# A change to a kernel

A Trainium2 kernel in Tile. Each change is traced through the code before it is run; then its result is given, and at the end why.

## The inputs

From the reference program:

~~~python
kernel_name = 'mk_adj_preln_d1_adj_256_c98efe'
def setup_inputs(seed: int = 0):
    np.random.seed(seed)
    _w = jnp.asarray
    def _rec_inputs():
        import jax
        import jax.numpy as jnp
        _gk = jax.random.key(seed)
        x = 7.22e-05 + 1 * jax.random.normal(jax.random.fold_in(_gk, 1), (32, 512, 256), jnp.float32)
        _w = (1.0 + jnp.arange(512, dtype=jnp.float32)) ** -0.5
        _w = _w / _w.mean()
        _pij = jnp.clip(0.0625 * _w[:, None] * _w[None, :], 0.0, 1.0)
        _a = jax.random.uniform(jax.random.fold_in(_gk, 2), (32, 512, 512)) < _pij
        _a = jnp.logical_or(_a, jnp.swapaxes(_a, -1, -2))
        _a = jnp.logical_or(_a, jnp.eye(512, dtype=bool))
        _af = _a.astype(jnp.float32)
        adj = _af
        return x, adj
    x, adj = _rec_inputs()
    def _L0_gnn_setup():
        import jax, jax.numpy as jnp
        import numpy as np
        from jax import lax
        DIM = 256
        EPS = 1e-05
        def _bn(h, g, b, m, v):
            scale = g / jnp.sqrt(v + EPS)
            return h * scale[None, :, None] + (b - m * scale)[None, :, None]
        def _conv1d(h, w, pad):
            return lax.conv_general_dilated(h, w, window_strides=(1,), padding=[(pad, pad)], dimension_numbers=('NCH', 'OIH', 'NCH'))
        key = jax.random.key(seed)
        ks = jax.random.split(key, 16)
        bs, n, d = (16, 2048, DIM)
        s = 0.05
        return {'x': jax.random.normal(ks[0], (bs, n, d), jnp.float32), 'mask': jnp.ones((bs, n, n), jnp.float32), 'w_se': jax.random.normal(ks[1], (3, d), jnp.float32) * s, 'b_se': jnp.zeros((3,), jnp.float32), 'conv1_w': jax.random.normal(ks[2], (d, d, 1), jnp.float32) * s, 'bn1_g': jnp.ones((d,), jnp.float32), 'bn1_b': jnp.zeros((d,), jnp.float32), 'bn1_m': jnp.zeros((d,), jnp.float32), 'bn1_v': jnp.ones((d,), jnp.float32), 'conv2_w': jax.random.normal(ks[3], (d, d, 17), jnp.float32) * s, 'bn2_g': jnp.ones((d,), jnp.float32), 'bn2_b': jnp.zeros((d,), jnp.float32), 'bn2_m': jnp.zeros((d,), jnp.float32), 'bn2_v': jnp.ones((d,), jnp.float32), 'w_msg': jax.random.normal(ks[4], (d, d), jnp.float32) * s, 'b_msg': jnp.zeros((d,), jnp.float32), 'w_ih': jax.random.normal(ks[5], (3 * d, 2 * d), jnp.float32) * s, 'b_ih': jnp.zeros((3 * d,), jnp.float32), 'w_hh': jax.random.normal(ks[6], (3 * d, d), jnp.float32) * s, 'b_hh': jnp.zeros((3 * d,), jnp.float32)}
    _L0_gnn_all = _L0_gnn_setup()
    _L0_gnn_in = {k: v for k, v in _L0_gnn_all.items() if k in ('w_se', 'b_se', 'conv1_w', 'bn1_g', 'bn1_b', 'bn1_m', 'bn1_v', 'conv2_w', 'bn2_g', 'bn2_b', 'bn2_m', 'bn2_v', 'w_msg', 'b_msg', 'w_ih', 'b_ih', 'w_hh', 'b_hh', )}
    del _L0_gnn_all
    return {
        "x": x,
        "adj": adj,
        "L0_gnn_w_se": _L0_gnn_in["w_se"],
        "L0_gnn_b_se": _L0_gnn_in["b_se"],
        "L0_gnn_conv1_w": _L0_gnn_in["conv1_w"],
        "L0_gnn_bn1_g": _L0_gnn_in["bn1_g"],
        "L0_gnn_bn1_b": _L0_gnn_in["bn1_b"],
        "L0_gnn_bn1_m": _L0_gnn_in["bn1_m"],
        "L0_gnn_bn1_v": _L0_gnn_in["bn1_v"],
        "L0_gnn_conv2_w": _L0_gnn_in["conv2_w"],
        "L0_gnn_bn2_g": _L0_gnn_in["bn2_g"],
        "L0_gnn_bn2_b": _L0_gnn_in["bn2_b"],
        "L0_gnn_bn2_m": _L0_gnn_in["bn2_m"],
        "L0_gnn_bn2_v": _L0_gnn_in["bn2_v"],
        "L0_gnn_w_msg": _L0_gnn_in["w_msg"],
        "L0_gnn_b_msg": _L0_gnn_in["b_msg"],
        "L0_gnn_w_ih": _L0_gnn_in["w_ih"],
        "L0_gnn_b_ih": _L0_gnn_in["b_ih"],
        "L0_gnn_w_hh": _L0_gnn_in["w_hh"],
        "L0_gnn_b_hh": _L0_gnn_in["b_hh"],
    }
~~~

## The kernel

This version passes the check below. Parts that the changes do not touch are left out, as marked.

~~~python
from contextlib import ExitStack
import concourse.bass as bass
import concourse.tile as tile
from concourse import mybir
from concourse.masks import make_identity
from concourse._compat import with_exitstack
F32 = mybir.dt.float32
BF16 = mybir.dt.bfloat16
AF = mybir.ActivationFunctionType
ALU = mybir.AluOpType
PSUM = bass.MemoryType.PSUM
P = 128
EPS = 1e-5
# ... lines 14 to 16 left out
    ("bn1_g", 2), ("bn2_g", 2), ("bn1_b", 2), ("bn2_b", 2),
    ("bn1_m", 2), ("bn2_m", 2), ("bn1_v", 2), ("bn2_v", 2),
    ("b_ih", 6), ("b_hh", 6),
]
_COL = {}
_NCOL = 0
for _n, _w in _VECS:
    _COL[_n] = _NCOL
    _NCOL += _w
from itertools import islice
# ... lines 27 to 33 stand in the diff
TURNED = 8
LEAD = 9
LONE = 6
HALF = 256
ORDER = (3, 0, 4, 2, 1)
GSCALE = (0.5, -0.5, -1.0 / 6.0, 1.0 / 6.0, 1.0)
@with_exitstack
def kernel_body(
    ctx: ExitStack,
# ... lines 43 to 55 left out
):
    nc = tc.nc
    B, N, D = x.shape
    NT = N // P
    ND = D // P
    NH, NZ, RV = ND * UG, 2 * ND * UG, ND * (UG + 1)
    def sizes(g):
        nu = STARTS[g + 1] - STARTS[g]
# ... lines 64 to 79 left out
    def met(name, r):
        for k, end in MADE.get(name, {}).items():
# ... lines 82 to 85 left out
    def done(*tiles):
        at = 0.0
        for a in tiles:
            for k, end in met(a.tensor.name, region(a)):
                if k[4]:
                    at = max(at, end + HAND)
        return at
    def after(who, outs, ins):
        at = 0.0
        for a in ins:
            for k, end in met(a.tensor.name, region(a)):
                if k[4]:
                    at = max(at, end if k[5] == who else end + HAND)
        for a in outs:
            at = max(at, BORN.get(a.tensor.name, 0.0))
            for k, end in met(a.tensor.name, region(a)):
                if k[5] != who:
                    at = max(at, end + HAND)
        return at
    def note(who, outs, ins, end):
        for a in ins:
            MADE.setdefault(a.tensor.name, {})[(*region(a), False, who)] = end
        for a in outs:
            r, known = region(a), MADE.setdefault(a.tensor.name, {})
            for k, _ in list(met(a.tensor.name, r)):
                if r[0] <= k[0] and k[1] <= r[1] and r[2] <= k[2] and k[3] <= r[3]:
                    del known[k]
            known[(*r, True, who)] = end
    class Pool:
        def __init__(self, pool, bufs, on_dram=False, on_psum=False):
            self.pool, self.bufs, self.rings = pool, bufs, {}
            self.on_dram, self.on_psum = on_dram, on_psum
            self.made, self.born = [], 0.0
        def tile(self, shape, dtype, **more):
            t = self.pool.tile(shape, dtype, **more)
            self.made.append(t.tensor.name)
            BORN[t.tensor.name] = self.born
            if self.on_psum:
                ON_PSUM.add(t.tensor.name)
            if self.on_dram:
                ON_DRAM.add(t.tensor.name)
            elif "name" in more:
                ring = self.rings.setdefault(more["name"], [])
                n = more.get("bufs", self.bufs)
                if len(ring) >= n:
                    BORN[t.tensor.name] = released(ring[-n]) + HAND
                ring.append(t.tensor.name)
            return t
        def over(self):
            return max(map(released, self.made)) + HAND
        def free(self, name, bufs=None):
            ring, n = self.rings.get(name, []), bufs or self.bufs
            return released(ring[-n]) + HAND if len(ring) >= n else 0.0
    ON_DRAM, ON_PSUM = set(), set()
    def pool_of(where, name, bufs, **more):
        pool = where.enter_context(tc.tile_pool(name=name, bufs=bufs, **more))
        return Pool(pool, bufs, more.get("space") == bass.MemoryType.DRAM, more.get("space") == PSUM)
    const = pool_of(ctx, "const", 1)
    front = pool_of(ctx, "front", 2)
# ... lines 145 to 158 left out
    class Engine:
        def __init__(self, name, engine, fixed, each, tail):
            self.name, self.engine, self.free = name, engine, 0.9
            self.fixed, self.each, self.tail = fixed, each, tail
        def dma_start(self, dst, src, **more):
            run = 4 * min(dst.ap[-1][1], src.ap[-1][1])
            name = "P" if self.name == "POOL" else "H"
            lanes = LANES.setdefault(name, [0.0] * 8)
            at = max(self.free, after("DMA", [dst], [src]), lanes[0])
            if name == "P":
                issue = (1.56 if more else 0.66) if run < 512 else 0.78 if run == 1024 else 0.55
# ... lines 170 to 173 left out
            flow = (self.free + (2.6 if name == "P" else 1.85), 4 * elements(dst) * dst.shape[0] / rate)
# ... lines 175 to 180 left out
                if (arrives, cost) == flow:
                    break
            lanes.pop(0)
            lanes.append(end)
            end += 1.0
            note("DMA", [dst], [src], end)
            self.engine.dma_start(dst, src, **more)
            return end
        def __getattr__(self, op):
# ... lines 190 to 196 stand in the diff
                if self.name == "ACT" and len(some) > 1 and some[1].tensor.name not in ON_PSUM:
                    fixed += 0.025
# ... lines 199 to 205 stand in the diff
    pool, sp = Engine("POOL", nc.gpsimd, 1.1, 0.0003, 0.0), Engine("SP", nc.sync, 0.0, 0.0, 0.0)
    narrow = False
    def on_pe(out, ins, took):
        nonlocal now
        now = max(now, after("PE", [out], ins)) + took
        more = 0.15 if took < 0.1 and elements(out) > P else 0.0
        note("PE", [out], ins, now + 0.163 + more)
    def matmul(ps, lhsT, rhs, **more):
        nonlocal narrow
# ... lines 215 to 217 left out
        nc.tensor.matmul(ps, lhsT, rhs, **more)
# ... lines 219 to 246 left out
    def store_at(t, dst, src):
        todo = [lambda: pool.dma_start(dst, src)]
# ... lines 249 to 256 left out
    XS, HT, HB, HR, HR_AT, HG, XN, XR = {}, {}, {}, {}, {}, {}, {}, {}
    NORMS, NORM_AT, HTS = {}, {}, []
    scaled = set()
    HD = {b: dram.tile([P, ND, N], F32, name=f"hd{b}") for b in range(B)}
    XD_ = {b: dram.tile([N, D], F32, name=f"xd{b}") for b in range(TURNED, B)}
    CD = {b: dram.tile([P, ND, N], F32, name=f"cd{b}") for b in range(B)}
    ND_ = {(b, d): dram.tile([P, N], F32, name=f"nd{b}_{d}") for b in range(B) for d in range(ND)}
    begun = told = 0
    def fetch(b, xs=None):
        if xs is None:
            pool_ = prep if b % 2 and b < TURNED else front
            xs = pool_.tile([P, NT, D], F32, name="x_sb" if pool_ is front else "x_odd", bufs=1)
        XS[b] = xs
        step = NT // 2 if b == 0 else NT
        for c in range(0, NT, step):
# ... lines 272 to 274 left out
    def load(b, xs=None):
        if b not in XS:
            fetch(b, xs)
        NORMS[b] = norm(b)
        NORM_AT[b] = done(XS[b])
    def row_free():
        return len(HTS) < 2 or not (HTS[-2] in HR or HTS[-2] is None and turning)
# ... lines 282 to 284 left out
    def load_row(b):
        if b not in HR and row_free():
            HTS.append(b)
            settle_stores()
            HR[b] = front.tile([P, ND, N], F32, name="hT", bufs=2)
            sp.dma_start(HR[b], HD[b])
            HR_AT[b] = done(HR[b])
    def load_graph(b):
        if b < B and b not in HG and begun > b:
            settle_stores()
            HG[b] = front.tile([P, ND, N], F32, name="hTg", bufs=1)
            sp.dma_start(HG[b], HD[b])
    def load_gates(b):
# ... lines 298 to 300 left out
        HB[b] = late.tile([P, ND, N], F32, name="hTb", bufs=2)
        sp.dma_start(HB[b], HD[b])
        HB_AT[b] = done(HB[b])
    def load_conv(b):
        if b < B and b not in XC and evacuated.get(b, 1e9) <= now:
            XC[b] = late.tile([P, ND, N], F32, name="xconv", bufs=2)
            sp.dma_start(XC[b], CD[b])
            XC_AT[b] = done(XC[b])
    def residual(b):
        if b not in XC or b in RES or now < max(XC_AT.get(b, 1e9), HB_AT.get(b, 1e9)):
            return
        dve.tensor_tensor(XC[b], XC[b], HB[b], op=ALU.add)
# ... lines 313 to 317 left out
    def load_sums(b):
        if b < B and b not in XN:
            settle_stores()
            XN[b] = late.tile([P, ND, N], F32, name="xnb", bufs=2)
            for d in range(ND):
                sp.dma_start(XN[b][:, d, :], ND_[b, d])
            XN_AT[b] = done(XN[b])
# ... lines 325 to 330 left out
    w1 = const.tile([P, ND, D], F32, name="w1")
    sp.dma_start(w1, conv1_w)
    wraw = prep.tile([P, ND, 2, 3, 3, D], F32, name="wraw")
    pool.memset(wraw[:, :, 0, 0, 0, :], 0.0)
    wflat = wraw.rearrange("p i a b c o -> p i (a b c) o")
    wmsg = const.tile([P, ND, D + 3], F32, name="wmsg")
    bmsg = const.tile([P, D + 3], F32, name="bmsg")
    ident = const.tile([P, P], F32, name="ident")
    make_identity(nc, ident)
    identb = const.tile([P, P], BF16, name="identb")
# ... lines 341 to 350 stand in the diff
        rsqrt(rs, vec[:, _COL["bn1_v"] : _COL["bn1_v"] + 2 * ND])
        return rs
    def bn_affine(rs):
        g, bb, m = (vec[:, _COL[f"bn1_{k}"] : _COL[f"bn1_{k}"] + 2 * ND] for k in "gbm")
        sc = const.tile([P, 2 * ND], F32, name="bn_scale")
        sh = const.tile([P, 2 * ND], F32, name="bn_shift")
        dve.tensor_tensor(sc, g, rs, op=ALU.mult)
        t = const.tile([P, 2 * ND], F32, name="bn_t")
        dve.tensor_tensor(t, m, sc, op=ALU.mult)
# ... lines 360 to 364 left out
    def zeros(g):
        at = input_of(g)
        for b in range(B + 1):
            v = U * b - STARTS[g]
# ... lines 369 to 373 left out
    class Graphs:
        def __init__(self):
            self.masks, self.asked = {}, 0
            self.right = front.tile([P, N], F32, name="right", bufs=1)
            halves = self.right.bitcast(BF16)
            self.augr = halves[:, :N].rearrange("p (c r k) -> p c r k", c=NT, r=4)
            self.rightb = halves[:, N:]
            self.augl = front.tile([P, NT, 32], BF16, name="augl", bufs=1)
            pool.memset(self.augr, 0.0)
            pool.memset(self.augl, 0.5)
            self.left = front.tile([P, P], BF16, name="left", bufs=1)
        def ask(self, more):
            for k in range(self.asked, min(self.asked + more, NT * B)):
                b, c = k // NT, k % NT
                m = self.masks[b, c] = front.tile([P, N], F32, name="m_sb", bufs=4)
                rows = adj[b].rearrange("(k i) m -> i k m", i=32)
                if b < TURNED:
                    sp.dma_start(m, adj[b, c * P : (c + 1) * P, :])
                for g in range(P // 32 if b >= TURNED else 0):
                    at = c * P + 32 * g
                    sp.dma_start(
                        m[32 * g : 32 * g + 32, :].rearrange("i (k j) -> i k j", j=32),
                        rows[:, :, at : at + 32],
                    )
                self.asked = k + 1
    gr = Graphs()
    def norm(b):
        xs = XS[b]
        st = front.tile([P, NT, 6], F32, name="st")
        mv = front.tile([P, NT, 2], F32, name="mv")
# ... lines 404 to 410 stand in the diff
                rsqrt(rstd[:, c + 1 - step : c + 1], mv[:, c + 1 - step : c + 1, 1])
            if c % 2:
# ... lines 413 to 424 stand in the diff
                        xs[:, c, :], xs[:, c, :], rstd[:, c : c + 1], shift[:, c : c + 1],
                        op0=ALU.mult, op1=ALU.add,
                    )
                    yield max(act.free, dve.free) + LAG
                    continue
                act.activation(
                    xs[:, c, :], xs[:, c, :], AF.Identity if b < TURNED else AF.Relu,
                    bias=shift[:, c : c + 1], scale=rstd[:, c : c + 1],
                )
                if c % 2 and c < NT - 1:
                    yield act.free + LAG if b != 1 else 0.0
    def norm_some(b):
        if now < NORM_AT[b] or b in scaled and act.free > now + BUSY:
            return False
        NORM_AT[b] = next(NORMS[b], NORM_AT[b])
        if NORMS[b].gi_frame is None:
# ... lines 441 to 443 left out
    def norm_t(b, d):
        xn = XS[b]
        if d == 0:
            settle_stores()
            HT[b] = front.tile([P, ND, N], F32, name="hT", bufs=2)
        ps = bank()
        for c in range(NT):
            turn(ps[:, c * P : (c + 1) * P], xn[:, c, d * P : (d + 1) * P])
        act.activation(HT[b][:, d, :], ps, AF.Relu)
        if d == ND - 1:
            XS.pop(b)
            if b < DIRECT:
                HG[b] = HT[b]
            store_at(act.free + 0.4, HD[b], HT[b])
    def conv1(g, b, o):
        hT = HT[b] if g == 0 else HR[b]
        v0, at = U * b - STARTS[g], input_of(g)
# ... lines 461 to 473 left out
        for q, v, k, n in parts:
            src = bass.AP(ps.tensor, ps.offset + n - n0, [ps.ap[0], (1, LEAD), (Q, k)])
            act.activation(
                at[:, q, o, v0 + v : v0 + v + k], src, AF.Relu,
                bias=bn1_sh[:, o : o + 1], scale=bn1_sc[:, o : o + 1],
            )
        if last == U:
            act.activation(
                at[:, LEAD : LEAD + N - Q * full, o, v0 + full], ps[:, Q * full - n0 : n1 - n0],
                AF.Relu, bias=bn1_sh[:, o : o + 1], scale=bn1_sc[:, o : o + 1],
            )
    def fives(src, n, rv, new, again=None):
        flat = src.rearrange("p q e -> p (q e)")
        def get(k, some=n):
            return src[:, k : k + 3 * some - 2 : 3, :]
        def sub(dst, a, b):
            if n == 2 and a > 2:
                dve.tensor_tensor(dst, over(a), get(b) if b < 3 else over(b), op=ALU.subtract)
                return
            some = n if a < 3 else n - 1
            dve.tensor_tensor(dst[:, :some, :], get(a, some), get(b, some), op=ALU.subtract)
            if a > 2:
                at = [src[:, 3 * n - 3 + b, :], flat[:, (b - 3) * rv + 1 : (b - 2) * rv + 1]]
                dve.tensor_tensor(
                    dst[:, some, :], flat[:, (a - 3) * rv + 1 : (a - 2) * rv + 1], at[b > 2],
# ... lines 499 to 503 left out
        def less2(dst, a, b):
            dve.scalar_tensor_tensor(dst, a, -2.0, b, op0=ALU.mult, op1=ALU.add)
# ... lines 506 to 529 left out
    def fives_alone(src, n, rv, t):
        flat = src.rearrange("p q e -> p (q e)")
        def each(op, ks):
            for m, some in ((slice(0, n - 1), None), (n - 1, flat)):
                def part(k):
                    if k is None:
                        return t[:, m, :]
                    if some is None or k < 3:
                        return src[:, k : k + 3 * n - 5 : 3, :] if some is None else src[:, 3 * n - 3 + k, :]
                    return flat[:, (k - 3) * rv + 1 : (k - 2) * rv + 1]
                op(t[:, m, :], *[part(k) for k in ks])
        def whole(op, ks):
            op(t, *[t if k is None else src[:, k : k + 3 * n - 2 : 3, :] for k in ks])
        def minus(a, b):
            op = lambda dst, x, y: dve.tensor_tensor(dst, x, y, op=ALU.subtract)
            (each if max(k for k in (a, b) if k is not None) > 2 else whole)(op, (a, b))
        def times(by):
            op = lambda dst, x, y: dve.scalar_tensor_tensor(dst, x, by, y, op0=ALU.mult, op1=ALU.add)
            def run(a, b):
                (each if max(k for k in (a, b) if k is not None) > 2 else whole)(op, (a, b))
# ... lines 550 to 560 left out
    def phases(name, n, rv, bufs):
        t = cv.tile([P, n * RV], F32, name=name, bufs=bufs)
        return t[:, : n * rv].rearrange("p (q e) -> p q e", e=rv)
    def x1_of(where, rv):
        t = where.tile([P, 6 * RV], F32, name="x1", bufs=1)
        return t[:, : 6 * rv].rearrange("p (q e) -> p q e", e=rv)
    def operands(g):
        rv = sizes(g)[3]
        h = h1[:, : Q * rv].rearrange("p (q e) -> p q e", q=Q)
        if g == 0:
            more = iter([cv, prep] * 2)
            firsts = fives(h, 6, rv, lambda: x1_of(next(more), rv), again=True)
        else:
            firsts = fives_alone(h, 6, rv, x1_of(cv, rv))
        for x1 in firsts:
            yield None
            if x1 is not None:
                yield from fives(x1, 2, rv, lambda: phases("x2", 2, rv, 6))
# ... lines 579 to 586 left out
    WD = [dram.tile([P, 3, ND, D], F32, name=f"wd{n}") for n in range(25)]
    def taps_of(src, new, inplace, parts):
# ... lines 589 to 591 left out
        for s in parts:
            dve.scalar_tensor_tensor(t[:, s], get(1, s), 2.0, get(0, s), op0=ALU.mult, op1=ALU.add)
            dve.scalar_tensor_tensor(t[:, s], get(2, s), 4.0, t[:, s], op0=ALU.mult, op1=ALU.add)
# ... lines 595 to 599 left out
        for s in parts:
            dve.tensor_tensor(t[:, s], get(0, s), get(1, s), op=ALU.subtract)
            dve.tensor_tensor(t[:, s], t[:, s], get(2, s), op=ALU.add)
# ... lines 603 to 605 left out
        for s in parts:
            dve.scalar_tensor_tensor(u[:, s], get(1, s), 2.0, t[:, s], op0=ALU.mult, op1=ALU.add)
# ... lines 608 to 614 left out
    def new_w():
        nonlocal taken
        taken += 1
        return cv.tile([P, ND, D], F32, name="w", bufs=RING)
    def store_w(dst, src):
        later(act.free + 0.3, lambda: pool.dma_start(dst, src))
    def store_sum(dst, a, b):
        def first():
            end = pool.dma_start(dst, a)
            later(end + 4.0, lambda: pool.dma_start(dst, b, accum_op=ALU.add))
        later(act.free + 0.3, first)
    def weights_first():
        nonlocal copies
        outer = taps_of(
            wraw.rearrange("p i a b c o -> p (i a) b c o"),
            lambda: prep.tile([P, 2 * ND, 3, D], F32, name="g", bufs=1),
            True, (slice(0, ND), slice(ND, 2 * ND)),
        )
        yield done(wraw) - 2.0
        for j1 in ORDER:
            g = next(outer)
            while g is None:
                yield 0.0
                g = next(outer)
            inner = taps_of(
                g, lambda: prep.tile([P, 2 * ND, D], F32, name="gg", bufs=2),
                False, (slice(0, 2 * ND),),
            )
            for j2 in ORDER:
                gg = next(inner)
                while gg is None:
# ... lines 646 to 652 left out
                for k in range(2):
                    half = gg.rearrange("p (i a) o -> p i a o", a=2)[:, :, k, :]
                    act.activation(w[k], half, AF.Copy, scale=GSCALE[j1] * GSCALE[j2])
# ... lines 656 to 661 left out
    def weights_again():
        for m in range(25, 25 * NG):
# ... lines 664 to 670 left out
            W_AT.append(done(*(w.values() if isinstance(w, dict) else [w])))
    again = weights_again()
    def load_weights(done):
        while len(WS) >= 25 and taken < done + RING and next(again, 0) is None:
# ... lines 675 to 684 left out
    def summed(g):
# ... lines 686 to 688 left out
        def columns(name, **more):
            return cv.tile([P, NZ], F32, name=name, **more)[:, :nz]
        def add(dst, a, b, op=ALU.add):
            SUMS.append((sums_at, lambda: dve.tensor_tensor(dst, a, b, op=op)))
        def onto(f, z, op=ALU.add):
# ... lines 694 to 696 left out
        def more(dst, a, k, b, op=ALU.add):
            SUMS.append((
                sums_at, lambda: dve.scalar_tensor_tensor(dst, a, k, b, op0=ALU.mult, op1=op)
            ))
        def both(dst, ps):
            nonlocal bank_at, sums_at
            if len(ps) == 1:
                act.activation(dst, ps[0], AF.Copy)
            else:
                for k, half in enumerate(ps):
                    n = half.shape[-1]
                    act.activation(dst[:, k * n : (k + 1) * n], half, AF.Copy)
# ... lines 709 to 711 left out
        for j1 in ORDER:
            got = yield
            sum_all(read)
            n3 = columns("n", bufs=2)
# ... lines 716 to 722 left out
            add(z[:, 0, :], z[:, 0, :], n3)
            got = yield
            both(z[:, 2, :], got)
            more(z[:, 2, :], n3, 4.0, z[:, 2, :])
            got = yield
            n2 = columns("n", bufs=2)
# ... lines 729 to 732 left out
            add(n2, n1, n2, ALU.subtract)
            more(n1, n1, 2.0, n2, ALU.subtract)
            add(zends, zends, n1[:, None, :].to_broadcast([P, 2, nz]))
            more(z[:, 1, :], n3, 2.0, n2)
            read = summed_to + len(SUMS)
            if j1 == 3:
                def first(z=z):
                    nonlocal y
                    y = cv.tile([P, 9 * NZ], F32, name="y")[:, : 9 * nz].rearrange("p (e f n) -> p e f n", e=3, f=3)
                    for f in range(3):
                        later(dve.free + 0.1, lambda f=f: act.activation(
                            y[:, :, f], z, AF.Copy, scale=float(1 << f)
# ... lines 745 to 748 left out
            else:
                for f in range(3):
                    onto(f, z, ALU.subtract if (f, j1) == (1, 2) else ALU.add)
        SUMS.append((sums_at, lambda: EVAC.extend(
            (dve.free + 0.3, y, g, b, o) for b in batches(g) for o in range(ND)
# ... lines 754 to 756 left out
    def batches(g):
        return range(STARTS[g] // U, (STARTS[g + 1] - 1) // U + 1)
    def evacuate():
# ... lines 760 to 764 left out
        v0 = U * b - STARTS[g]
# ... lines 766 to 768 left out
        if g == 0 and b < 2:
            if o == 0:
                XC[b] = late.tile([P, ND, N], F32, name="xconv", bufs=2)
            full = N // Q
            for dst, src in (
                (XC[b][:, o, : Q * full].rearrange("p (u h k) -> p k h u", h=2, k=9), ys[:, :, :, c : c + full]),
                (XC[b][:, o, Q * full :], ys[:, : N - Q * full, 0, c + full]),
            ):
                act.activation(
                    dst, src, AF.Identity, bias=bn2_sh[:, o : o + 1], scale=bn2_sc[:, o : o + 1]
# ... lines 779 to 782 left out
        part = late.tile([P, Q * U], F32, name="part", bufs=2)[:, : Q * (last - first)]
        act.activation(
            part.rearrange("p (u h k) -> p k h u", h=2, k=9),
            ys[:, :, :, c : c + last - first],
            AF.Identity, bias=bn2_sh[:, o : o + 1], scale=bn2_sc[:, o : o + 1],
# ... lines 788 to 805 left out
    def all_operands():
        for g in range(NG):
            yield from operands(g)
    xs = all_operands()
    def operand_some():
# ... lines 811 to 815 left out
        got = next(xs)
        if got is not None:
# ... lines 818 to 829 left out
    def convolution():
# ... lines 831 to 844 left out
        done = None
        def hand():
            nonlocal done, in_product
            in_product = False
            if done is not None:
                got, done = done, None
                sums.send(got)
        for g in range(NG):
            sums = summed(g)
            next(sums)
            nu, nh, nz, rv = sizes(g)
            if g == 1:
                first_ctx.close()
                cps = pool_of(ctx, "cps2", 1, space=PSUM)
                pair = [cps.tile([P, N], F32, name=f"ps_c{k}") for k in range(2)]
                matmul(pair[1][:, :NH], ident, h1[:, :NH], start=True, stop=True)
                wide = True
            for n in range(25):
                at_product = m = 25 * g + n
# ... lines 864 to 871 stand in the diff
                    late_pools()
                yield lambda: len(X2) > m and len(WS) > m
                for k in (m, m + 1):
                    if 25 <= k < len(X2) and k not in XD and k % 25 != LONE:
                        XD[k] = ends(X2[k], sizes(k // 25)[3])
                        X_AT[k] = dve.free + LAG
                yield max(X_AT[m], W_AT[m], bank_at if g > 0 else 0.0)
                if exp_waits:
                    yield lambda: not exp_waits
# ... lines 881 to 898 left out
                else:
# ... lines 900 to 904 left out
                    else:
                        product(ps[0], (2, x2[:, 1, :], 0), clear=(True, False))
                        act.activation(ps[1], ps[0], AF.Copy)
# ... lines 908 to 913 left out
                done = ps if g > 0 else [ps]
# ... lines 915 to 918 left out
                if g > 0:
                    yield lambda: done is None
            hand()
    def late_pools():
# ... lines 923 to 926 left out
        whh = late.tile([P, ND, 3 * D], F32, name="whh")
        wih = late.tile([P, 2 * ND, 3 * D], F32, name="wih")
        sp.dma_start(whh, w_hh)
        sp.dma_start(wih, w_ih)
        wsum = late.tile([P, 3, 3, D], F32, name="wsum")
# ... lines 932 to 936 left out
    def weight_sums():
        for k, w in enumerate((whh, wih[:, :ND], wih[:, ND:])):
            a11, a12 = w[:, 0, :D], w[:, 1, :D]
            a21, a22 = w[:, 0, D : 2 * D], w[:, 1, D : 2 * D]
            s1, s2, s4 = (wsum[:, k, j, :] for j in range(3))
            dve.tensor_tensor(s1, a21, a22, op=ALU.add)
# ... lines 943 to 972 left out
    def messages(b, msg, c):
        ps = bank()[:, : D + 3]
        matmul_sum(ps, [(HG[b][:, i, c * P : (c + 1) * P], wmsg[:, i, :]) for i in range(ND)])
        dve.tensor_tensor(msg[:, c, : D + 3], ps, bmsg, op=ALU.add)
        if c % 2:
            m = msg[:, c - 1 : c + 1, :D]
            later(dve.free + 0.3, lambda: act.activation(m, m, AF.Relu))
    def factors(msg):
        settle_stores()
        augl, augr, v = gr.augl, gr.augr, msg[:, :, D:]
        s = v[:, :, :3]
        sq = front.tile([P, NT, 4], F32, name="sq", bufs=1)
        parts = front.tile([P, NT, 3, 4], BF16, name="parts", bufs=1)
        dve.scalar_tensor_tensor(sq[:, :, :3], s, -1.0, s, op0=ALU.mult, op1=ALU.mult)
        dve.tensor_reduce(v[:, :, 3:4], sq[:, :, :3], axis=mybir.AxisListType.X, op=ALU.add)
        dve.tensor_copy(parts[:, :, 0, :], v)
        dve.tensor_tensor(sq, v, parts[:, :, 0, :], op=ALU.subtract)
        dve.tensor_copy(parts[:, :, 1, :], sq)
        dve.tensor_tensor(parts[:, :, 2, :], sq, parts[:, :, 1, :], op=ALU.subtract)
        dve.tensor_copy(
            augl[:, :, :27].rearrange("p c (k m i) -> p c k m i", k=3, i=3),
            parts[:, :, None, :, :3].to_broadcast([P, NT, 3, 3, 3]),
        )
        dve.tensor_copy(
            augr[:, :, 0, :27].rearrange("p c (k m i) -> p c k m i", k=3, i=3),
            parts[:, :, :, None, :3].to_broadcast([P, NT, 3, 3, 3]),
# ... lines 999 to 1001 left out
        dve.tensor_copy(augr[:, :, 1:, :], augr[:, :, :1, :].to_broadcast([P, NT, 3, 32]))
    def factors_t():
# ... lines 1004 to 1006 left out
        act.activation(gr.left, ps[:, :P], AF.Copy)
        ps = bank()
        for c in range(NT):
            turn_parts(ps[:, c * P : (c + 1) * P], gr.augr[:, c].rearrange("p r k -> p (r k)"))
        act.activation(gr.rightb, ps, AF.Copy)
    def kernel_exp(at, msg):
# ... lines 1013 to 1019 left out
        for c in range(NT):
# ... lines 1021 to 1025 left out
        for c in range(NT):
            act.activation(at[:, c, :], pss[c], AF.Exp, scale=2.0, bias=msg[:, c, D + 3 :])
    def masked(b, at, c):
        if (b, c) not in gr.masks:
            gr.ask(NT * b + c + 1 - gr.asked)
        if b < TURNED:
            m, ps = gr.masks.pop((b, c)), bank()
            for k in range(NT):
                turn(ps[:, k * P : (k + 1) * P], m[:, k * P : (k + 1) * P])
            part = at[:, :, c * P : (c + 1) * P]
            dve.tensor_tensor(part, ps.rearrange("p (k n) -> p k n", k=NT), part, op=ALU.mult)
# ... lines 1037 to 1041 left out
        dve.tensor_tensor(at[:, c, :], gr.right, at[:, c, :], op=ALU.mult)
    def gather(b, msg, at, d):
        ps = bank()
        matmul_sum(ps, [(msg[:, c, d * P : (d + 1) * P], at[:, c, :]) for c in range(NT)])
        sums = gr.right if d == 0 else at[:, 0, :]
        act.activation(sums, ps, AF.Copy)
        store_at(act.free + 0.4, ND_[b, d], sums)
    XB = x.rearrange("b (k i) d -> b i k d", i=32)
    OB = out.rearrange("b (k i) d -> b i k d", i=32)
    def blocks(t, rows, o):
        for g in range(P // 32):
            at = o * P + 32 * g
            sp.dma_start(
                t[32 * g : 32 * g + 32, :].rearrange("i (k j) -> i k j", j=32),
                rows[:, :, at : at + 32],
            )
    def load_res(b, o):
        if (b, o) not in XR:
            XR[b, o] = late.tile([P, Q * U], F32, name="part", bufs=2)[:, :N]
            blocks(XR[b, o], XB[b], o)
    def begin(b):
        nonlocal begun, turning
        if b >= TURNED:
            yield lambda: b not in NORMS
            yield NORM_AT[b]
            xs = XS.pop(b)
            pool.dma_start(XD_[b].rearrange("(c p) d -> p c d", p=P), xs)
            yield done(XD_[b])
            xb = xs.rearrange("p c d -> p (c d)").rearrange("p (o n) -> p o n", o=ND)
            for o in range(ND):
                blocks(xb[:, o, :], XD_[b].rearrange("(k i) d -> i k d", i=32), o)
            yield max(done(xb), front.free("hT", 2))
# ... lines 1074 to 1076 left out
            HT[b] = front.tile([P, ND, N], F32, name="hT", bufs=2)
            turning = True
            for o in range(ND):
                dve.transpose(HT[b][:, o, :], xb[:, o, :])
# ... lines 1081 to 1083 left out
            pool.dma_start(HD[b], HT[b])
            begun, turning = b + 1, False
# ... lines 1086 to 1095 left out
        for d in range(ND):
            yield gps.free("ps_g")
            norm_t(b, d)
            if d == ND - 1:
                begun, turning = b + 1, False
# ... lines 1101 to 1103 left out
    def rows(g, b):
        nonlocal made, made_at
        for o in range(ND):
            yield gps.free("ps_g")
            conv1(g, b, o)
            if o == ND - 1 and b == batches(g)[-1]:
                made, made_at = g + 1, act.free + LAG
            yield now
        HT.pop(b, None)
# ... lines 1113 to 1142 left out
        at = front.tile([P, NT, N], F32, name="at", bufs=1)
# ... lines 1144 to 1165 left out
    def gates(b):
# ... lines 1167 to 1196 left out
        def mix_next(r, ps_n, z, o, s):
            MIXED[0] += 1
            act.activation(
                r[:, s], ps_n[:, s], AF.Tanh,
                bias=vec[:, _COL["b_ih"] + 2 * ND + o : _COL["b_ih"] + 2 * ND + o + 1],
# ... lines 1202 to 1233 left out
        def store(y, o, s):
            for g in range(P // 32):
                at = slice(32 * g, 32 * g + 32)
                dst = OB[b][:, s.start // 32 : s.stop // 32, o * P + 32 * g : o * P + 32 * g + 32]
# ... lines 1238 to 1267 left out
        def unit(o):
# ... lines 1269 to 1313 left out
            if fast:
                if o == 0:
                    if b == FIRST_FAST:
                        weight_sums()
                    if RES.get(b, 1e9) > now:
                        yield from some_new(4)
# ... lines 1320 to 1332 left out
                def given(i, g):
# ... lines 1334 to 1349 left out
                def spread(ps):
                    dve.tensor_tensor(ps[:, hi], ps_z[:, lo], fifth, op=ALU.add)
                    return dve.free + LAG
                ps_r = acc.tile([P, N], F32, name="ps_acc")
                term(ps_r[:, lo], given(0, 0), part_of(0, lo), begin=True, of=(0, 1))
# ... lines 1355 to 1360 left out
                term(ps_r[:, lo], given(0, 0), part_of(0, lo), of=(2,))
# ... lines 1362 to 1364 left out
                act.activation(ps_z[:, lo], ps_r[:, lo], AF.Copy)
                copy_at = act.free + LAG
                yield now
                yield from some_new(4 if o == 0 else 2)
# ... lines 1369 to 1374 left out
                term(ps_r[:, lo], given(1, 0), part_of(1, lo))
# ... lines 1376 to 1378 left out
                act.activation(fifth, ps_r[:, hi], AF.Copy)
# ... lines 1380 to 1382 left out
                if o == 0 and MIXED[0] == MIXED[1]:
                    ps_h = acc.tile([P, N], F32, name="ps_acc")
                    yield from hidden(ps_h, 0)
                    yield from hidden(ps_h, 1)
                yield from some_new(4)
                yield r_at
                term(ps_z[:, lo], given(0, 1), summed_t(1))
# ... lines 1390 to 1396 left out
                if ps_h is None:
# ... lines 1398 to 1402 left out
                    yield from hidden(ps_h, 0)
                    yield from hidden(ps_h, 1)
# ... lines 1405 to 1409 left out
                term(ps_z[:, lo], given(1, 1), summed_t(3), end=True)
# ... lines 1411 to 1432 left out
            elif NEW:
                yield from some_new(4)
            if not fast:
                ps_r = acc.tile([P, N], F32, name="ps_acc")
                ps_h = None
                yield from products(ps_r, o, 0, (0,), of=(0, 2))
                if o == 0:
                    ps_h = acc.tile([P, N], F32, name="ps_acc")
                    yield from products(ps_h, o, 2, (0,), lambda: hidden_half(ps_h))
# ... lines 1442 to 1444 left out
                yield from products(ps_r, o, 0, (1, 2), reset, (0, 2))
                if ps_h is None and not is_last(o):
                    ps_h = acc.tile([P, N], F32, name="ps_acc")
                    yield from products(ps_h, o, 2, (0,), lambda: hidden_half(ps_h))
                if ps_h is not None:
# ... lines 1450 to 1465 left out
                yield from products(ps_z, o, 1, (0, 1, 2), update)
            if o == 0:
                load_gates(b + 1)
            if not is_last(o):
                reset_hidden()
                yield hidden_at
                yield from products(
# ... lines 1473 to 1485 left out
        for o in range(ND):
            yield from unit(o)
    turn_of = 0
    def sum_some():
        if not SUMS:
            return False
        if EVAC if SUMS[0][0] is None else SUMS[0][0] > max(now, dve.free) + 0.1:
# ... lines 1493 to 1495 left out
    def norm_ahead():
        for b in list(NORMS)[:2]:
            if begun > 0 and (b < G or told >= b - 4) and norm_some(b):
                return True
        return False
    def background():
# ... lines 1502 to 1506 left out
        for n, some in sorted(first, key=lambda e: e[0]):
            if n < near and some():
# ... lines 1509 to 1528 left out
            pass
    def all_graphs():
        for b in range(B):
            yield from graph(b)
    def all_begins():
        for b in range(G, B):
            yield lambda: b in XS and not rows_wait
            yield from begin(b)
    rows_wait = turning = False
    def all_rows():
# ... lines 1539 to 1547 stand in the diff
                    freed >= g - 1 and begun > b and not turning and at_product >= 25 * g - 4
                    and (b in HR or row_free())
                )
                if b == batches(g)[0]:
                    zeros(g)
                rows_wait = True
                yield front.free("hT", 2) - 0.5
                yield lambda: row_in(b)
                if b + 1 in batches(g) and b + 1 < begun:
                    later(max(now + 2.5, front.free("hT", 2) - 0.5), lambda b=b: load_row(b + 1))
                yield HR_AT[b]
                yield from rows(g, b)
                del HR[b]
                rows_wait = b + 1 in HR
    def all_gates():
        yield lambda: late is not None
        for b in range(B):
            yield from gates(b)
    streams = {
        "rows": (all_rows(), 1e9, -2.0),
# ... lines 1568 to 1573 left out
    clock = {name: at for name, (_, _, at) in streams.items()}
# ... lines 1575 to 1615 left out
    now = max(5.0, done(ident))
# ... lines 1617 to 1624 left out
    for _ in range(NT // 2):
# ... lines 1626 to 1628 left out
    dve.tensor_tensor(
        brz, vec[:, _COL["b_ih"] : _COL["b_ih"] + 2 * ND], vec[:, _COL["b_hh"] : _COL["b_hh"] + 2 * ND],
        op=ALU.add,
    )
    dve.tensor_scalar(brz, brz, 0.5, None, op0=ALU.mult)
    bn = const.tile([P, ND], F32, name="bn")
    dve.tensor_scalar(
        bn, vec[:, _COL["b_hh"] + 2 * ND : _COL["b_hh"] + 3 * ND], 0.5, None, op0=ALU.mult
# ... lines 1637 to 1639 left out
    for b in (2, 3):
        at = (b - 2) * NT * D
        load(b, spare[:, at : at + NT * D].rearrange("p (c d) -> p c d", d=D))
    sp.dma_start(wmsg[:, :, :D], w_msg)
    sp.dma_start(wmsg[:, :, D:], w_se)
    sp.dma_start(bmsg[:, :D], b_msg.to_broadcast([P, D]))
    sp.dma_start(bmsg[:, D:], b_se.rearrange("k o -> o k").to_broadcast([P, 3]))
# ... lines 1647 to 1650 left out
    while streams:
        names = [k for k in streams if hold[k] is None or hold[k]()]
# ... lines 1653 to 1670 left out
        if got is None:
# ... lines 1672 to 1678 left out
        elif got is not None:
# ... lines 1680 to 1687 left out
def kernel(**inputs):
# ... lines 1689 to 1691 left out
    from concourse import mybir as _mybir
    from concourse.bass_utils import run_bass_kernel_spmd as _run
    given = {k: _np.asarray(v) for k, v in inputs.items()}
    par = {k[len(_L):]: v for k, v in given.items() if k.startswith(_L)}
    sent = {
        "x": given["x"],
        "adj": given["adj"],
# ... lines 1699 to 1710 left out
    for name, a in sent.items():
# ... lines 1712 to 1720 left out
~~~

## The check

Each version is built for the chip and then run in the instruction-level simulator with its race detector on. The run must end, and the outputs must be finite and agree with the reference within bounds. A version can fail by a data race, a semaphore race, a deadlock, NaN or inf, wrong values, a read of memory that it has not written, or a refusal by the build. The simulator fills memory that was never written with NaN and refuses most reads of bytes that still belong to an earlier tile. Tile gives a tile its slot at its first write; tiles of one tag take their slots in the order in which the code first writes them, while other ready work may be reordered; a deadlock over slots is found when the kernel is built.

## Change 1, to the kernel above

~~~diff
--- before.py
+++ after.py
@@ -27,7 +27,7 @@
 G = 4
 U = 29
 Q = 18
-STARTS = (0, 87, 228, 368, 508, 648, 788, 928)
+STARTS = (0, 116, 252, 388, 523, 658, 793, 928)
 NG = len(STARTS) - 1
 UG = max(j - i for i, j in zip(STARTS, STARTS[1:]))
 PER = (STARTS[-1] - STARTS[1]) / (NG - 1) / U
@@ -190,7 +190,8 @@
             def issue(*tiles, **more):
                 some = [t for t in tiles if hasattr(t, "ap")]
                 given = [v for k, v in more.items() if k in ("bias", "scale") and hasattr(v, "ap")]
-                at = max(self.free, after(self.name, some[:1], some[1:] + given))
+                outs = some[:1] + [v for k, v in more.items() if k == "accum_out"]
+                at = max(self.free, after(self.name, outs, some[1:] + given))
                 wide = some[0].ap[-1][0] > 8 and self.name == "ACT"
                 each = self.each * (1.95 if wide else 1.0)
                 fixed = 0.04 if op == "memset" else self.fixed
@@ -199,7 +200,8 @@
                 if len(some) > 1 and some[0].dtype == some[1].dtype == BF16:
                     each = 0.3 * each
                 self.free = at + fixed + each * max(elements(t) for t in some) + 0.1 * len(given)
-                note(self.name, some[:1], some[1:] + given, self.free + self.tail)
+                self.free += 0.2 * (len(outs) - 1)
+                note(self.name, outs, some[1:] + given, self.free + self.tail)
                 getattr(self.engine, op)(*tiles, **more)
             return issue
     dve, act = Engine("DVE", nc.vector, 0.066, 0.00106, 0.115), Engine("ACT", nc.scalar, 0.05, 0.00087, 0.12)
@@ -341,10 +343,13 @@
     dve.tensor_copy(identb, ident)
     mhalf = const.tile([P, 4], F32, name="mhalf")
     pool.memset(mhalf, -0.5)
-    def rsqrt(dst, var):
+    def rsqrt(dst, var, scale=None):
         n = dst.shape[-1]
         t = front.tile([P, 4], F32, name="veps")
-        dve.tensor_scalar(t[:, :n], var, EPS, None, op0=ALU.add)
+        if scale is None:
+            dve.tensor_scalar(t[:, :n], var, EPS, None, op0=ALU.add)
+        else:
+            dve.tensor_scalar(t[:, :n], var, scale, EPS, op0=ALU.mult, op1=ALU.add)
         pool.tensor_tensor(dst, t[:, :n], mhalf[:, :n], op=ALU.pow)
     def bn_scales():
         rs = const.tile([P, 2 * ND], F32, name="bn_rs")
@@ -404,7 +409,26 @@
         rstd = front.tile([P, NT], F32, name="rstd")
         shift = front.tile([P, NT], F32, name="shift")
         step = NT // 2 if b == 0 else NT
-        for c in range(NT):
+        by_act = G <= b
+        if by_act:
+            sq = front.tile([P, D], F32, name="sq_out", bufs=1)
+            less, sums = mv[:, :, 0], st[:, :, 0]
+            for c in range(NT):
+                act.activation(sq, xs[:, c, :], AF.Copy, accum_out=sums[:, c : c + 1])
+                yield act.free if c % 2 else 0.0
+            dve.tensor_scalar(less, sums, -1.0 / D, None, op0=ALU.mult)
+            yield dve.free + 0.2
+            for c in range(NT):
+                act.activation(
+                    sq, xs[:, c, :], AF.Square, bias=mv[:, c, 0:1], accum_out=mv[:, c, 1:2]
+                )
+                yield act.free if c % 2 else 0.0
+            rsqrt(rstd, mv[:, :, 1], 1.0 / D)
+            yield done(rstd) + 0.3
+            dve.tensor_tensor(shift, less, rstd, op=ALU.mult)
+            scaled.add(b)
+            yield dve.free + 0.2
+        for c in range(0 if by_act else NT):
             dve.bn_stats(st[:, c, :], xs[:, c, :])
             dve.bn_aggr(mv[:, c, :], st[:, c, :])
             if (c + 1) % step == 0:
@@ -413,12 +437,13 @@
                 yield done(rstd) + 0.3 if c == NT - 1 and b != 1 else 0.0
         for c0 in range(0, NT, step):
             k = slice(c0, c0 + step)
-            dve.scalar_tensor_tensor(
-                shift[:, k], mv[:, k, 0], -1.0, rstd[:, k], op0=ALU.mult, op1=ALU.mult
-            )
-            if b != 1:
-                scaled.add(b)
-            yield dve.free + 0.2 if b != 1 else 0.0
+            if not by_act:
+                dve.scalar_tensor_tensor(
+                    shift[:, k], mv[:, k, 0], -1.0, rstd[:, k], op0=ALU.mult, op1=ALU.mult
+                )
+                if b != 1:
+                    scaled.add(b)
+                yield dve.free + 0.2 if b != 1 else 0.0
             for c in range(c0, c0 + step):
                 if b == 0 and c % 2:
                     dve.tensor_scalar(
@@ -864,8 +889,6 @@
                 if n == 6:
                     yield lambda: not EVAC
                 load_weights(W_BASE[m] if m < len(W_BASE) else taken)
-                if m == 4:
-                    yield lambda: begun >= G
                 if m == 24:
                     yield lambda: len(WS) >= 25
                 if late is None and len(WS) >= 25 and len(X2) >= 25 and begun >= TURNED and gathered >= DIRECT and prep.over() <= now + 1.0:
@@ -1539,9 +1562,8 @@
         nonlocal rows_wait
         for b in range(G):
             yield from begin(b)
-            if b in batches(0):
-                yield done(HT[b])
-                yield from rows(0, b)
+            yield done(HT[b])
+            yield from rows(0, b)
         for g in range(1, NG):
             for b in batches(g):
                 yield lambda: (
~~~

### Trace

1. The diff in order.
 - `STARTS` becomes `(0, 116, 252, 388, 523, 658, 793, 928)`. This moves `UG`, `NH`, `NZ`, `RV`, `PER` and `batches(g)`.
 - `issue` and `note` count `accum_out` as an output in the host's time model.
 - `rsqrt` gets an optional `scale`.
 - `norm` for `b >= 4` uses ACT sums, and a new tile `sq_out` ([128, 256] F32, one slot, pool `front`).
 - The `shift` formula is skipped for those batches.
 - The wait `begun >= G` at `m == 4` is removed.
 - `all_rows` now calls `rows(0, b)` for all of 0..3.

2. Sizes. The groups hold 116, 136, 136, 135, 135, 135 and 135 units, in total 928 = 32 * 29. `UG` falls from 141 to 136, `NH` from 282 to 272, `NZ` from 564 to 544, `RV` from 284 to 274. Group 0 grows: `rv` is 2 * 117 = 234, so `h1[:, : Q * rv]` takes 4212 columns, under 18 * 274 = 4932 if `h1` has the full `Q * RV`; its creation is left out. With `nz` = 4 * 116 = 464 fp32, a product is 1856 bytes, inside one 2 KiB bank. The later groups use `pair`, two banks, with `nh` at most 272. `matmul(pair[1][:, :NH], ...)` covers 272 columns. The shapes fit.

3. Space. `sq_out` adds 1024 bytes per partition. Against it, `y` loses 9 * 20 * 4 = 720, `x1` 240, and the six `x2` tiles 6 * 80 = 480 bytes. That is 1440 bytes before `n` and `h1`. `y`, `x1`, `x2` and `n` lie in another pool, `cv`, which lives beside `front` during the convolution. The complete total cannot be formed from the printed lines, but the printed balance shrinks.

4. Which batches go where? `batches(0)` = range(0, 115 // 29 + 1) = 0..3. `batches(1)` = range(4, 251 // 29 + 1) = 4..8. Batch 3 formerly came through `HR`; `conv1` with `g == 0` now reads `HT[3]`, which `begin(3)` makes through `norm_t`. `yield done(HT[b])` comes before `HT.pop(b, None)`, so the key exists. `made` becomes 1 at `b == batches(g)[-1]`, that is 3, so every batch's columns 29b..29b+28 of the input are written before the operands of group 0 are traced.

5. Does the removed wait at `m == 4` leave something open? Products wait for `len(X2) > m`. The start condition of the operands is left out, yet `made` exists to gate them and is set after `rows(0, 3)`, which follows `begin(3)` in the same generator. By then `begun` is 4, so the removed condition is implied. It was a host-side yield, not a semaphore; Tile still derives the dependencies.

6. Can the host streams lock? Rows of group 1 now end with batch 8, so they need `begun > 8`, where formerly batch 7 sufficed. `begin(8)` is in `all_begins` and needs `b in XS`, `not rows_wait` and its norm. `rows_wait` is left at `b + 1 in HR`, false when batch 8 is not begun, since `load_row(b + 1)` is queued only if `b + 1 < begun`. Its norm needs `told >= 4`, which comes from the graph side. `late_pools()` needs `begun >= TURNED`; its test is passed again at m = 26, after X2[25] exists and thus `begun` is at least 9, before the wait `not EVAC` at n = 6. The updates of `told` and the fetch conditions are left out. No printed cycle appears.

7. Boundary pieces. 252 = 8*29+20, 388 = 13*29+11, 523 = 18*29+1, 658 = 22*29+20, 793 = 27*29+10. The extreme is batch 18: group 3 has one unit, group 4 has 28. In `evacuate` the first gives `last - first` = 1, a part of 18 columns, and `(u h k)` with u = 1, h = 2, k = 9 is valid. The other has 504 columns, below 522. In `conv1`, `v0` is 522 - 388 = 134, the last unit of 135, with column 135 as the guard that `rv = ND * (nu + 1)` provides. The limits of `parts` are left out; the printed writes are general in `v` and `k`.

8. The new norm, batch 4. `sums` is `st[:, :, 0]`, [128, 4] at step 6. The four Copy activations each write one sum over 256 values, so all four are written before `less` = sums * (-1/256) reads them. `less` is `mv[:, :, 0]`. Square then uses `bias=mv[:, c, 0:1]`, giving (x - mean)^2, and its sum lands in `mv[:, c, 1:2]`. `rsqrt(..., 1.0 / D)` forms sum/256 + EPS and raises it to -0.5. `shift` = less * rstd = -mean * rstd, the same sign as the old formula. Only element 0 of each `st` row is read, so the unwritten five do not matter. `for c in range(0 if by_act else NT)` does not run for NT, leaving the old statistics out.

9. Legality. The Trainium skill's page on activation LUTs gives func(scale * in + bias), with a [128,1] pointer bias and an accumulator output. All operands are SBUF F32. The `tensor_scalar` with two immediates is ordinary DVE work. The pages on ScalarE do not limit the accumulator to certain functions. Same-engine read-after-write needs a semaphore by the skill's Vector page; ACT to DVE, DVE to ACT and POOL to DVE pass through named tiles, so Tile tracks them. Only this kernel's host clock misses `accum_out` without the second hunk, and that hunk adds it.

10. Can one slot of `sq_out` deadlock? `norm_ahead` tries two entries, so norm 5 (in `x_odd`) may start while norm 4 is paused. The second `sq_out` then waits for release of the first, whose later writes stand later in the trace. Those writes belong to a tile that already has its slot, and they depend only on norm 4's `st`, `mv` and `xs`. `st` and `mv` have two slots. The scheduler may place the ready writes ahead of the blocked one, so the first tile is released and no cycle closes. From batch 8 there is one `x_sb` slot, so at most one such norm runs with data.

11. Does the later start of group 0 endanger `spare`, which holds x of batches 2 and 3? Its origin is left out. `begin(3)` still follows `rows(0, 2)` as before, and the operands now start after it rather than around it, which makes reuse safer.

12. Weighing. The arithmetic is right, the bank limit holds, and the removed wait is implied by `made`. The riskiest new access is the interleaved one-slot `sq_out`, closed by the fact that norm 4's remaining writes depend on nothing from norm 5. Residual doubt lies in the left-out stream conditions for batch 8 and the one-unit piece of batch 18. The forecast is a pass.

Verdict before the run: it passes the check (chance of passing: 75 in 100).

### Result

The version deadlocked.

~~~text
DeadlockException: Deadlock detected!
Tile sq_out_1238 (needed by I-1239, InstActivation from kernel.py::205) is waiting for a slot of tag 'sq_out' (without tag= or offset=, a tile's tag is its name) of pool 'front' (bufs=1); all of that tag's slots are held by sq_out_1165.
Tile m_sb_1460 (needed by I-1461, InstDMACopy from kernel.py::187) is waiting for a slot of tag 'm_sb' (without tag= or offset=, a tile's tag is its name) of pool 'front' (bufs=4); all of that tag's slots are held by m_sb_1179, m_sb_1204, m_sb_1222, m_sb_1257.
If the tiles on a line above must be live at the same time, raise bufs= for their tag or give some of them another tag.
  line 1739, in kernel: with _tile.TileContext(nc) as tc:
~~~

## Trying a fix

The message says that `sq_out_1238` waits for the only `sq_out` slot, held by `sq_out_1165`. `norm` makes this tile once per batch with `bufs=1` and writes it eight times, between yields. `norm_ahead` takes the first two entries of `NORMS`, so a second norm traces its first Copy while the first, likely batch 4, still owes writes to its own tile. Those come later in the trace than I-1239. Step 10 relied on their being moved ahead; the kernel enters `tc.manual_schedule()`, in the lines left out, which keeps each engine's instructions in the order written, so the scheduler could not do that. The `m_sb` line, with four held masks, is likely the backlog. The added tile line set it off. A repair must remove the slot handover between interleaved norms. The contents are never read, so one scratch tile shared by all norms suffices, without the 1024 bytes of a second slot.

~~~diff
--- before.py
+++ after.py
@@ -403,4 +403,5 @@
                 self.asked = k + 1
     gr = Graphs()
+    sq_out = front.tile([P, D], F32, name="sq_out", bufs=1)
     def norm(b):
         xs = XS[b]
@@ -412,5 +413,5 @@
         by_act = G <= b
         if by_act:
-            sq = front.tile([P, D], F32, name="sq_out", bufs=1)
+            sq = sq_out
             less, sums = mv[:, :, 0], st[:, :, 0]
             for c in range(NT):
~~~

With one `sq_out` tile no norm waits for another to release it; the remaining dependencies are write after write on ACT, in trace order, which cannot close a cycle. The space stays at 1024 bytes. The new risk is small: the host clock no longer delays the second norm by a slot release, so the streams may interleave differently. A second deadlock over `m_sb`, or a fault in the later groups that the build never reached, is the main doubt. Chance of passing: 80 in 100.

The patched version passed the check.

The run confirms that sharing one scratch tile removes the deadlock, though the patched version was not run on a chip. It does not show which accessor kept the old tile alive, nor to which batches the two named tiles belong; those parts, and reading the `m_sb` line as backlog, stay inferences. The patch cures the fault and gives up no part of the change: all the writes of `sq_out` are on ACT, and its contents are never read. No second place to mend shows in the printed lines.

## Why change 1 failed

The rule that decides the case comes from Tile's release scheme together with `tc.manual_schedule()`, which this kernel enters and which makes each engine issue its instructions in the order written: a slot is freed only by a release that depends on all accessors of its tile, those traced later included. Tiles of one tag take their slots in the order of their first writes. Before the change the tiles made inside `norm` that are printed, `st`, `mv`, `rstd` and `shift`, had the two slots of `front`, which match the two norms that `norm_ahead` steps.

On a chip. The build stops while the instructions are being ordered, so no program exists and nothing reaches a chip.

The trace in hindsight. Step 10 asked the right question and closed it wrongly. It found that norm 5 may start while norm 4 is paused, then wrote "The scheduler may place the ready writes ahead of the blocked one, so the first tile is released and no cycle closes." That reordering was not permitted: under `tc.manual_schedule()` ACT issues its instructions in the order written, so the older tile's later writes stay behind the blocked one.

The printed code showed the danger: `bufs=1`, a tile made per generator, `yield act.free if c % 2 else 0.0` between its writes, and `list(NORMS)[:2]` in `norm_ahead`.

Step 12 then called the interleaved `sq_out` the riskiest new access and relied on the same argument. The patched version bears out that this slot was what blocked the build. Since it passed, the group bounds and batch ranges of steps 2 to 4 and the one-unit piece of step 7 gave no fault.

To carry over. When a change makes a tile inside a generator that yields between its accesses, count how many such generators can be open together. If that count exceeds the slots of the tile's tag and `tc.manual_schedule()` fixes the engine's order, do not close the slot wait on the hope that the scheduler reorders the older tile's later writes.
